# A change to a kernel

A Trainium2 kernel in raw Bass. Each change is traced through the code before it is run; then its result is given, and at the end why.

## The inputs

From the reference program:

~~~python
kernel_name = 'mk_flamingo_gated_d4_seqx_r4_1551c4'
~~~

The reference program's inputs, by name, type and shape:

~~~text
x: float32 [2, 1024, 256]
ctx_1024: float32 [2, 77, 256]
mask_BxS2_bf1: bool [2, 77]
g_xattn: float32 [4]
g_ffn: float32 [4]
L0_xattn_fm_w: float32 [16, 16]
L0_xattn_fm_b: float32 [16]
L0_xattn_fc_w: float32 [256, 512]
L0_xattn_fc_b: float32 [256]
L0_ffn_wg_red: float32 [16, 256]
L0_ffn_wg: float32 [8, 16]
L0_ffn_w1: float32 [8, 256, 1024]
L0_ffn_b1: float32 [8, 1024]
L0_ffn_w2: float32 [8, 1024, 256]
L0_ffn_b2: float32 [8, 256]
L1_xattn_W_lin: float32 [512, 256]
L1_xattn_b_lin: float32 [256]
L1_xattn_W_gate: float32 [512, 256]
L1_xattn_b_gate: float32 [256]
L1_ffn_gate_w: float32 [8, 256]
L1_ffn_w_gate: float32 [8, 256, 352]
L1_ffn_w_up: float32 [8, 256, 352]
L1_ffn_w_down: float32 [8, 352, 256]
L1_ffn_sw_gate: float32 [256, 352]
L1_ffn_sw_up: float32 [256, 352]
L1_ffn_sw_down: float32 [352, 256]
L1_ffn_shared_gate_w: float32 [1, 256]
L2_xattn_WQ: float32 [16, 256, 64]
L2_xattn_WK: float32 [16, 256, 64]
L2_xattn_WV: float32 [16, 256, 64]
L2_xattn_WO: float32 [1024, 256]
L2_ffn_w1: float32 [1024, 256]
L2_ffn_conv_w: float32 [1024, 1, 3]
L2_ffn_conv_b: float32 [1024]
L2_ffn_w2: float32 [256, 1024]
L3_xattn_g_x: float32 [256]
L3_xattn_b_x: float32 [256]
L3_xattn_g_l: float32 [256]
L3_xattn_b_l: float32 [256]
L3_xattn_Wq: float32 [256, 1024]
L3_xattn_Wkv: float32 [256, 2048]
L3_xattn_Wout: float32 [1024, 256]
L3_xattn_g_o: float32 [256]
L3_xattn_b_o: float32 [256]
L3_ffn_cn_w1: float32 [256, 256]
L3_ffn_cn_b1: float32 [256]
L3_ffn_cn_w2: float32 [256, 128]
L3_ffn_cn_b2: float32 [128]
L3_ffn_cn_w3: float32 [128, 64]
L3_ffn_cn_b3: float32 [64]
L3_ffn_cn_w4: float32 [64, 1]
L3_ffn_cn_b4: float32 [1]
L3_ffn_gc_w1: float32 [256, 128]
L3_ffn_gc_b1: float32 [128]
L3_ffn_gc_w2: float32 [128, 64]
L3_ffn_gc_b2: float32 [64]
L3_ffn_gc_w3: float32 [64, 1]
L3_ffn_gc_b3: float32 [1]
L3_ffn_adaptive_range: float32 [1]
~~~

## The kernel

This version passes the check below. Parts that the changes do not touch are left out, as marked.

~~~python
from contextlib import ExitStack
import numpy as np
import concourse.bass as bass
from concourse import mybir
F32 = mybir.dt.float32
BF16 = mybir.dt.bfloat16
U8 = mybir.dt.uint8
U32 = mybir.dt.uint32
ALU = mybir.AluOpType
ACT = mybir.ActivationFunctionType
AX = mybir.AxisListType
P = 128
B, S, D = 2, 1024, 256
T = B * S
NT = T // P
NB = T // 512
KD = D // P
C = 77
# ... lines 19 to 28 left out
TS = 256
# ... lines 30 to 32 left out
DH = 64
KV = C + S
NKT = -(-KV // P)
KL = KV - (NKT - 1) * P
MAGIC = float(3 * 2 ** 22)
NEG = -1.0e30
EPS_LN = 1e-5
ALL_STAGES = (0, 1, 2, 3, 4, 5, 6, 7)
def build(nc, A, out, stages=ALL_STAGES):
    ctx = ExitStack()
    with ctx:
        def sb(name, shape, dt=F32):
            return ctx.enter_context(nc.sbuf_tensor(name, shape, dt))
        def sem(name):
            return ctx.enter_context(nc.semaphore(name))
        X = sb("x_res", [P, NT, D])
        XN = sb("xn_tok", [P, NT, D])
        XNT = sb("xn_feat", [P, KD, T])
        CT = sb("ctx_feat", [P, KD, B * C])
        CX = sb("ctx_tok", [C, B, D])
        ident = sb("ident", [P, P])
        identb = sb("identb", [P, P], BF16)
        ones = sb("ones", [P, P])
        gates = sb("gates", [P, 8])
        tg = sb("tg", [P, 8])
        sgn = sb("sgn", [P, 4])
        lnst = sb("lnst", [P, NT, 6])
        lnmv = sb("lnmv", [P, NT, 2])
# ... lines 61 to 71 stand in the diff
            words = n if dt == F32 else n // 2
            v = region[0:rows, at:at + words]
            if dt != F32:
                v = v.bitcast(dt)
            if len(shape) == 2:
                v = v.rearrange("p (a b) -> p a b", a=shape[0])
            if len(shape) == 3:
                v = v.rearrange("p (a b c) -> p a b c", a=shape[0], b=shape[1])
            return v
# ... lines 81 to 162 left out
        xnf = XN[:, :, :].rearrange("p a b -> p (a b)")
        s5_q1f = [cut(AR, 4096 + D * i, D) for i in range(2)]
        s5_q1 = cut(AR, 4608, 2, D, dt=BF16)
        s5_hp = [cut(xnf, 1028 * i, S + 2) for i in range(2)]
        s5_cw = cut(small, 256, HID2 // P, 4)
        s5_n = cut(small, 288, 16)
# ... lines 169 to 191 stand in the diff
        s7_w4 = cut(WO, 832, 1, rows=64)
        s7_w4b = cut(WO, 840, P, rows=64)
        s7_g1 = cut(WO, 1000, KD, P)
        s7_g2 = cut(WO, 1256, 64)
# ... lines 196 to 213 left out
        const_in = sem("const_in")
        stage_end = sem("stage_end")
# ... lines 216 to 229 stand in the diff
        dn_mm, dn_add = sem("dn_mm"), sem("dn_add")
        op0_sb, gv_sb = sem("op0_sb"), sem("gv_sb")
# ... lines 232 to 241 left out
        t5_tr, t5_q, t5_q2, t5_tr2, t5_q2t, t5_o, t5_add = (
            sem("t5_tr"), sem("t5_q"), sem("t5_q2"), sem("t5_tr2"), sem("t5_q2t"), sem("t5_o"), sem("t5_add"))
# ... lines 244 to 250 stand in the diff
        n7_mm, n7_act, n7_dve = sem("n7_mm"), sem("n7_act"), sem("n7_dve")
# ... lines 252 to 265 left out
        def meet(eng, s):
            eng.drain().then_inc(stage_end, 1)
            eng.wait_ge(stage_end, 4 * ends[s])
        ln_no = {}
# ... lines 270 to 276 stand in the diff
                xn_no[ln_no[s] + j] = m
# ... lines 278 to 282 left out
        at_no = {s: i for i, s in enumerate(x for x in stages if x in (0, 4))}
# ... lines 284 to 291 stand in the diff
            def ld(dst, src, s):
                sp.dma_start(dst, src).then_inc(s, 16)
            for b in range(4):
                ld(X[:, 4 * b:4 * b + 4, :], A["x"].rearrange("(t p) d -> p t d", p=P)[:, 4 * b:4 * b + 4, :], const_in)
# ... lines 296 to 301 left out
            def before(s):
                i = stages.index(s)
                if i >= 2:
                    sp.wait_ge(stage_end, 4 * (i - 1))
            def now(s):
                i = stages.index(s)
                if i >= 1:
                    sp.wait_ge(stage_end, 4 * i)
            def vo_trip(s):
# ... lines 311 to 313 left out
                for u in range(4):
                    b, half = u // 2, u % 2
                    sp.wait_ge(vo_sb, B * H * a + 8 * (u + 1))
# ... lines 317 to 358 left out
            for s in stages:
# ... lines 360 to 396 left out
                elif s == 5:
                    ld(s5_w1, A["s5_w1t"].rearrange("(k p) n -> p k n", p=P), w_in[5])
# ... lines 399 to 414 stand in the diff
                                     (s7_w3, A["s7_w3"]), (s7_w4, A["s7_w4"]),
# ... lines 416 to 418 left out
            sp.wait_ge(stage_end, 4 * len(stages))
            for b in range(4):
                sp.dma_start(out.rearrange("(t p) d -> p t d", p=P)[:, 4 * b:4 * b + 4, :], X[:, 4 * b:4 * b + 4, :]).then_inc(out_done, 16)
            sp.wait_ge(out_done, 64)
        @block.tensor
        def _(pe):
            def mm(o, lhsT, rhs, start=True, stop=True, **kw):
                return pe.matmul(o, lhsT, rhs, start=start, stop=stop, **kw)
            def layer_norm(n, tr):
                for g in range(4):
                    pe.wait_ge(ln_xn, NT * xn_no[n] + 4 * g + 4)
# ... lines 430 to 538 left out
            def expert_tiles(st):
                n_up = HID0 // P if st == 1 else 3
                wts = s1_w if st == 1 else s3_w
                def turn(i):
# ... lines 543 to 545 left out
                    for k in range(KD):
                        for j in range(SUB):
                            c0 = k * TS + j * P
# ... lines 549 to 551 left out
                for i in range(SLOTS[st] + 1):
                    if i < SLOTS[st]:
# ... lines 554 to 556 left out
                        for m in range(n_up):
# ... lines 558 to 563 left out
                            else:
                                rows = I1C[m]
                                for half in range(2):
                                    for k in range(KD):
                                        c0 = half * I1 + m * P
# ... lines 569 to 614 left out
            def stage3():
# ... lines 616 to 626 left out
                for i in range(NB + 1):
                    if i < NB:
# ... lines 629 to 631 left out
                        for m, rows in enumerate(I1C):
# ... lines 633 to 635 left out
                            for half in range(2):
                                for k in range(KD):
                                    c0 = half * I1 + m * P
# ... lines 639 to 654 left out
            def stage2():
# ... lines 656 to 675 left out
                for t in range(NT):
# ... lines 677 to 679 left out
                    for k in range(4):
                        src = XNT if k < 2 else s2_wct
                        last = mm(PS[:, 6 + t % 2, :], src[:, k % 2, t * P:(t + 1) * P], s2_w[:, k], start=(k == 0), stop=(k == 3))
                    last.then_inc(x2_mm, 1)
            def stage5():
                pe.wait_ge(q5_n, 1)
                mm(PS[:, 0, 0:2], ones[:, :], s5_n[:, 0:2]).then_inc(q5_s, 1)
                for t in range(NT):
# ... lines 688 to 690 left out
                    bank = PS[:, 1 + t % 3, :].bitcast(BF16)
# ... lines 692 to 697 left out
                for b in range(B):
                    for m in range(8):
# ... lines 700 to 705 left out
                        for half in range(2):
                            for k in range(KD):
                                c0 = b * S + half * 512
# ... lines 709 to 713 left out
                    for i in range(10):
# ... lines 715 to 721 left out
                        if 1 <= i <= 8:
# ... lines 723 to 726 left out
                            bank = PS[:, u % 2, :].bitcast(BF16)
# ... lines 728 to 738 left out
            def stage6():
                layer_norm(ln_no[6] + 1, tr_no[6])
                pe.wait_ge(cn6_x, 1)
                for k in range(KD):
                    for b in range(B):
# ... lines 744 to 820 stand in the diff
                pe.wait_ge(m7, 1)
# ... lines 822 to 871 left out
        def _(act):
            chain = [0]
            def link(ins):
                chain[0] += 1
                ins.then_inc(act_chain, 1)
                act.wait_ge(act_chain, chain[0])
# ... lines 878 to 985 left out
            def stage5():
                layer_norm(ln_no[5])
                for t in range(NT):
                    act.wait_ge(q5_tr, t + 1)
                    act.activation(s5_qt[:, :, t * P:(t + 1) * P], PS[:, 1 + t % 3, :].bitcast(BF16)[:, 0:D].rearrange("p (k n) -> p k n", k=KD), ACT.Copy).then_inc(q5_t, 1)
                    if t % 4 == 3:
                        g = t // 4
                        act.activation(s5_srow[:, g * 512:(g + 1) * 512], PS[:, 4 + g, :], ACT.Copy).then_inc(q5_r, 1)
                for b in range(B):
                    for m in range(9):
                        n = 8 * b + m
                        if m < 8:
# ... lines 998 to 1000 left out
                            act.activation(s5_y[:, m], s5_hp[n % 2][:, 1:S + 1], ACT.Identity, bias=s5_cw[:, m, 3:4], scale=s5_cw[:, m, 1:2]).then_inc(h5_y0, 1)
# ... lines 1002 to 1004 left out
                    for i in range(9):
                        t = 8 * b + i
                        if i < 8:
# ... lines 1008 to 1010 left out
                            act.activation(s5_q2[:, t % 2], s5_q2f[t % 2], ACT.Copy, bias=-MAGIC).then_inc(t5_q2, 1)
                        if i >= 1:
                            u = t - 1
                            act.wait_ge(t5_tr2, u + 1)
                            if u >= 2:
# ... lines 1016 to 1022 stand in the diff
                act.wait_ge(ln_var, n0 + 3)
                act.activation(lnsd[0:C, 0:B], lnve[0:C, 0:B], ACT.Sqrt).then_inc(ln_std, 1)
                act.wait_ge(cn6_tr, 1)
                for k in range(KD):
                    last = act.activation(s6_cnt[:, k], PS[:, k, 0:B * C], ACT.Identity, bias=s6_gb[:, 1, k:k + 1], scale=s6_gb[:, 0, k:k + 1])
# ... lines 1028 to 1068 stand in the diff
                act.wait_ge(gc7_mm, 1)
                act.activation(s7_gh1, PS[:, 0, 0:B], ACT.Gelu, bias=s7_b[:, 4:5]).then_inc(gc7, 1)
                act.wait_ge(gc7_mm, 2)
                act.activation(s7_gh2[0:64], PS[0:64, 1, 0:B], ACT.Gelu, bias=s7_b[0:64, 5:6]).then_inc(gc7, 1)
                act.wait_ge(gc7_mm, 3)
                act.activation(s7_gf, PS[:, 2, 0:B], ACT.Sigmoid, bias=s7_b[:, 7:8]).then_inc(gc7, 1)
# ... lines 1075 to 1102 left out
        def _(pool):
# ... lines 1104 to 1108 left out
            for st in zeroed:
                n = SLOTS[st] * SUB
                pool.dma_start(xs_dram[st].rearrange("(p a) d -> p a d", p=P), zero[:, :].unsqueeze(1).broadcast_to([P, n, D])).then_inc(zero_out, 16)
            def expert_tiles(st):
# ... lines 1113 to 1124 left out
                for t in range(NT):
                    for j in range(top):
                        dst = XN[:, t, :] if j == 0 else s3_y2[:, t]
                        pool.indirect_dma_start(dst, None, ys_dram[st], bass.IndirectOffsetOnAxis(ap=pos_i[:, j, t:t + 1], axis=0))\
                            .then_inc(per["yg_in", st], 16)
# ... lines 1130 to 1135 stand in the diff
            chain = [0]
            def link(ins):
                chain[0] += 1
                ins.then_inc(dve_chain, 1)
                dve.wait_ge(dve_chain, chain[0])
            def layer_norm(n, tr=None, src=X, gb=None):
# ... lines 1142 to 1147 left out
                dve.tensor_scalar(lnve[:, :], lnmv[:, :, 1], EPS_LN, None, ALU.add).then_inc(ln_var, 1)
                dve.wait_ge(ln_std, n + 1)
                link(dve.reciprocal(lnrs[:, :], lnsd[:, :]))
                for t in range(NT):
                    dve.tensor_scalar(XN[:, t, :], src[:, t, :], lnmv[:, t, 0:1], lnrs[:, t:t + 1], ALU.subtract, ALU.mult).then_inc(ln_xn, 1)
                if tr is None:
                    dve.wait_ge(ln_xn, NT * (xn_no[n] + 1))
# ... lines 1155 to 1412 left out
            def stage5():
# ... lines 1414 to 1443 left out
                for b in range(B):
                    for m in range(9):
                        n = 8 * b + m
                        if m < 8:
# ... lines 1448 to 1450 left out
                            dve.tensor_tensor(s5_hp[n % 2][:, 1:S + 1], PS[:, 2 * (n % 2):2 * (n % 2) + 2, :].rearrange("p a n -> p (a n)"),
                                              s5_srow[:, b * S:(b + 1) * S], ALU.mult).then_inc(h5_hp, 1)
                        if m >= 1:
# ... lines 1454 to 1457 left out
                            dve.scalar_tensor_tensor(out=y, in0=s5_hp[u % 2][:, 2:S + 2], scalar=s5_cw[:, m - 1, 2:3], in1=y, op0=ALU.mult, op1=ALU.add).then_inc(h5_y1, 1)
                    for i in range(10):
# ... lines 1460 to 1473 left out
                        if i >= 2:
                            u = t - 2
                            link(dve.tensor_scalar(s5_o2[:, u:u + 1], s5_o2[:, u:u + 1], tg[:, 6:7], None, ALU.mult))
                            dve.wait_ge(t5_o, u + 1)
# ... lines 1478 to 1484 stand in the diff
                for b in range(B):
                    last = dve.bn_stats(lnst[0:C, b, :], CX[:, b, :])
# ... lines 1487 to 1490 left out
                dve.tensor_scalar(lnve[0:C, 0:B], lnmv[0:C, 0:B, 1], EPS_LN, None, ALU.add).then_inc(ln_var, 1)
                link(dve.tensor_copy(s6_mbf, s6_mb))
                link(dve.tensor_scalar(s6_mbf, s6_mbf, -1.0, -NEG, ALU.add, ALU.mult))
                dve.wait_ge(ln_std, n0 + 3)
                link(dve.reciprocal(lnrs[0:C, 0:B], lnsd[0:C, 0:B]))
# ... lines 1496 to 1563 stand in the diff
                dve.wait_ge(ln_fv, 4 * (tr_no[7] + 1))
                dve.wait_ge(w_in[7], 16 * 8)
                link(dve.tensor_reduce(s7_mean, XNT[:, :, :].rearrange("p k (b n) -> p k b n", b=B), AX.X, ALU.add))
                dve.tensor_scalar(s7_g3b, ones[0:64, :], s7_g3, None, ALU.mult)
                dve.tensor_scalar(s7_w4b, ones[0:64, :], s7_w4, None, ALU.mult)
                dve.tensor_scalar(s7_mean, s7_mean, 1.0 / S, None, ALU.mult).then_inc(m7, 1)
# ... lines 1570 to 1586 left out
                for t in range(NT):
                    dve.wait_ge(f7_tr, t + 1)
                    dve.scalar_tensor_tensor(out=X[:, t, :], in0=PS[:, t % 8, 0:D], scalar=tg[:, 7:8], in1=X[:, t, :], op0=ALU.mult, op1=ALU.add).then_inc(f7_add, 1)
            todo = {0: stage0, 1: stage1, 2: stage2, 3: stage3, 4: stage4, 5: stage5, 6: stage6, 7: stage7}
# ... lines 1591 to 1596 stand in the diff
def layouts(i):
# ... lines 1598 to 1678 left out
~~~

## The check

Each version is built for the chip and then run in the instruction-level simulator with its race detector on. The run must end, and the outputs must be finite and agree with the reference within bounds. A version can fail by a data race, a semaphore race, a deadlock, NaN or inf, wrong values, a read of memory that it has not written, or a refusal by the build. The simulator fills memory that was never written with NaN and refuses most reads of bytes that still belong to an earlier tile.

## Change 1, to the kernel above

~~~diff
--- before.py
+++ after.py
@@ -61,11 +61,13 @@
         lnve = sb("lnve", [P, NT])
         lnsd = sb("lnsd", [P, NT])
         lnrs = sb("lnrs", [P, NT])
-        WE = sb("w_even", [P, 10240])
+        WE = sb("w_even", [P, 9216])
         WO = sb("w_odd", [P, 8192])
         AR = sb("arena", [P, 16384])
         small = sb("small", [P, 640])
         zero = sb("zero_row", [P, D])
+        onesb = sb("onesb", [P, P], BF16)
+        OT = sb("out_feat", [P, 4, S])
         PS = ctx.enter_context(nc.psum_tensor("ps", [P, 8, 512], F32))
         def cut(region, at, *shape, rows=P, dt=F32):
             n = int(np.prod(shape))
@@ -169,23 +171,31 @@
         s5_am, s5_sc, s5_is = cut(small, 304, NT), cut(small, 320, NT), cut(small, 336, NT)
         s5_m2, s5_c2, s5_o2 = cut(small, 352, NT), cut(small, 368, NT), cut(small, 384, NT)
         s6_wout = cut(WE, 0, 8, D)
-        s6_wc = [[cut(WE, 2048 + 768 * i + 256 * j, KD, P) for j in range(3)] for i in range(2)]
-        s6_q = [cut(AR, 3280 * i, S) for i in range(2)]
-        s6_k = [cut(AR, 3280 * i + 1024, 1104) for i in range(2)]
-        s6_v = [cut(AR, 3280 * i + 2128, NKT, P) for i in range(2)]
-        s6_p = [cut(AR, 6560 + 1104 * i, 1104) for i in range(2)]
-        s6_pt = [cut(AR, 8768 + 1152 * i, NKT, P) for i in range(2)]
-        s6_o = [cut(AR, 11072 + 128 * i, P) for i in range(2)]
-        s6_ot = [cut(AR, 11328 + 128 * i, P) for i in range(2)]
-        s6_cn = cut(AR, 11584, B, D, rows=C)
-        s6_cnt = cut(AR, 12096, KD, B * C)
-        s6_mb = AR[0:1, 12416:12416 + 40].bitcast(U8)[:, 0:B * C]
-        s6_mbf = cut(AR, 12480, B * C, rows=1)
-        s6_out = XN
+        s6_wq, s6_wk, s6_wv = (cut(WE, 2048 * (i + 1), KD, 8 * P) for i in range(3))
+        s6_gob = cut(WE, 8192, 2, D)
+        s6_kx = [cut(WE, 8704 + 154 * i, 2, C) for i in range(2)]
+        s6_mkb = cut(WE, 9012, B, 2 * C, dt=BF16)
+        s6_p = [[cut(WO, 1536 + 1104 * (2 * i + h), 1104) for h in range(2)] for i in range(2)]
+        s6_q = [cut(WO, 5952 + 1024 * i, S) for i in range(2)]
+        s6_pt = [[cut(AR, 4608 * i + 2304 * h, NKT, 2 * P) for h in range(2)] for i in range(2)]
+        s6_k = [cut(AR, 9216 + 1024 * i, S) for i in range(2)]
+        s6_v = [cut(AR, 11264 + 1152 * i, NKT, P) for i in range(2)]
+        s6_r = [cut(AR, 13568 + 256 * i, 2 * P) for i in range(2)]
+        s6_rb = [cut(AR, 14080 + 256 * i, 4, DH) for i in range(2)]
+        s6_z = [cut(AR, 14592 + 512 * i, 2, D) for i in range(2)]
+        s6_cnt = cut(AR, 15616, KD, B * C)
+        s6_mb = AR[0:1, 15924:15924 + 40].bitcast(U8)[:, 0:B * C]
+        s6_mbf = cut(AR, 15968, B * C, rows=1)
+        s6_cn = cut(AR, 0, B, D, rows=C)
+        s6_ot = [cut(xnf, S * c, S) for c in range(4)] + [OT[:, c, :] for c in range(4)]
         s6_gb = cut(small, 400, 4, KD)
-        s6_gob = cut(WE, 3600, 2, D)
-        s6_mx, s6_sm, s6_rc = cut(small, 420, 2), cut(small, 424, 4), cut(small, 434, 2)
-        s6_sc = PS[:, 0:3, :].rearrange("p a n -> p (a n)")[:, 0:KV]
+        s6_cm, s6_nm = cut(small, 420, 2, 2), cut(small, 424, 2, 2)
+        s6_sm, s6_rc = cut(small, 428, 2, 4), cut(small, 436, 2, 4)
+        psf = PS[:, :, :].rearrange("p a n -> p (a n)")
+        s6_sc = [psf[:, 0:KV], psf[:, 5 * 512 - KV:5 * 512]]
+        s6_main = [psf[:, 0:S], psf[:, 3 * 512:3 * 512 + S]]
+        at2 = PS[:, 2, 0:C]
+        s6_both = bass.AP(tensor=at2.tensor, offset=at2.offset, ap=[at2.ap[0], [512 - C, 2], [1, C]])
         s7_w1 = cut(WO, 0, KD, D)
         s7_w2 = cut(WO, 512, KD, P)
         s7_w3 = cut(WO, 768, 64)
@@ -216,14 +226,14 @@
         memset_done = sem("memset_done")
         dve_chain = sem("dve_chain")
         act_chain = sem("act_chain")
-        wa_in = {s: sem(f"wa{s}_in") for s in (1, 3, 6)}
+        wa_in = {s: sem(f"wa{s}_in") for s in (1, 3)}
         w_in = [sem(f"w{s}_in") for s in range(8)]
         ln_var, ln_std, ln_xn = sem("ln_var"), sem("ln_std"), sem("ln_xn")
         ln_tr, ln_fa, ln_fv = sem("ln_tr"), sem("ln_fa"), sem("ln_fv")
         prep_mm, prep_sb = sem("prep_mm"), sem("prep_sb")
         vo_mm, vo_sb, vo_in = sem("vo_mm"), sem("vo_sb"), sem("vo_in")
         vo_out = [sem(f"vo_out{u}") for u in range(4)]
-        we_in = {(s, i): sem(f"we{s}_{i}_in") for s, i in ((3, 1), (6, 0), (6, 1))}
+        we_in = {(s, i): sem(f"we{s}_{i}_in") for s, i in ((3, 1),)}
         at_s, at_sub, at_exp, at_p = sem("at_s"), sem("at_sub"), sem("at_exp"), sem("at_p")
         at_tr, at_pta, at_ptv, at_o, at_add = (sem("at_tr"), sem("at_pta"), sem("at_ptv"), sem("at_o"), sem("at_add"))
         gt_mm, gt_sb = sem("gt_mm"), sem("gt_sb")
@@ -244,7 +254,8 @@
         c6_mm, c6_sb = sem("c6_mm"), sem("c6_sb")
         a6_s, a6_mx, a6_p, a6_tr, a6_o, a6_on = (
             sem("a6_s"), sem("a6_mx"), sem("a6_p"), sem("a6_tr"), sem("a6_o"), sem("a6_on"))
-        o6_tr, o6_t, o6_mm, o6_add = sem("o6_tr"), sem("o6_t"), sem("o6_mm"), sem("o6_add")
+        a6_rb, o6_mm, o6_z, o6_sd = sem("a6_rb"), sem("o6_mm"), sem("o6_z"), sem("o6_sd")
+        z6_in, m6_sb, g6_sb, x6_b = sem("z6_in"), sem("m6_sb"), sem("g6_sb"), sem("x6_b")
         q5_n, q5_s, q5_w, q5_r = sem("q5_n"), sem("q5_s"), sem("q5_w"), sem("q5_r")
         cn6_x, cn6_tr, cn6_f, a6_pta, a6_ptv = sem("cn6_x"), sem("cn6_tr"), sem("cn6_f"), sem("a6_pta"), sem("a6_ptv")
         m7, gc7_mm, gc7, f7_tr, f7_add = sem("m7"), sem("gc7_mm"), sem("gc7"), sem("f7_tr"), sem("f7_add")
@@ -270,7 +281,7 @@
         n = 0
         for s in stages:
             ln_no[s] = n
-            n += 1 if s != 6 else 4
+            n += 1 if s != 6 else 3
         xn_no, m = {}, 0
         for s in stages:
             for j in range(2 if s == 6 else 1):
@@ -284,8 +295,17 @@
         gt_no = {s: i for i, s in enumerate(x for x in stages if x in (1, 3))}
         up_base = {1: 0, 3: E0 * NB if 1 in stages else 0}
         dn_base = {1: 0, 3: NT if 1 in stages else 0}
-        def c6_done(g):
-            return 8 + min(g // 2, 120)
+        NU = 128
+        t6_no, t6_sb, done = {}, {}, {"act": 0, "dve": 0}
+        for u in range(NU + 2):
+            batch = [(4, u - 2)] if u >= 2 else []
+            batch += [(i, u - 1) for i in range(4)] if 1 <= u <= NU else []
+            batch += [("r", (u - 2) // 2)] if u % 2 == 0 and u >= 2 else []
+            for key in batch:
+                eng = "dve" if key[0] in (2, 3) else "act"
+                done[eng] += 1
+                t6_no[key] = len(t6_no)
+                t6_sb[t6_no[key]] = (eng, done[eng])
         block = ctx.enter_context(nc.Block())
         @block.sync
         def _(sp):
@@ -399,16 +419,13 @@
                     ld(s5_w2, A["s5_w2t"].rearrange("(m p) d -> p m d", p=P), w_in[5])
                     ld(s5_cw, A["s5_cw"], w_in[5])
                 elif s == 6:
+                    ld(s6_gb, A["s6_gb"], w_in[6])
+                    ld(s6_mb, A["mask"], w_in[6])
+                    ld(s6_gob, A["s6_gob"].partition_broadcast(P), w_in[6])
+                    ld(s6_wq, A["s6_wq"].rearrange("(k p) n -> p k n", p=P), w_in[6])
+                    ld(s6_wk, A["s6_wk"].rearrange("(k p) n -> p k n", p=P), w_in[6])
+                    ld(s6_wv, A["s6_wv"].rearrange("(k p) n -> p k n", p=P), w_in[6])
                     ld(s6_wout, A["s6_wout"].rearrange("(c p) d -> p c d", p=P), w_in[6])
-                    ld(s6_gb, A["s6_gb"], w_in[6])
-                    ld(s6_gob, A["s6_gob"].partition_broadcast(P), w_in[6])
-                    now(6)
-                    ld(s6_mb, A["mask"], w_in[6])
-                    for c in range(8):
-                        if c >= 2:
-                            sp.wait_ge(c6_mm, 16 * (c - 1))
-                        for j in range(3):
-                            ld(s6_wc[c % 2][j], A[("s6_wq", "s6_wk", "s6_wv")[j]].rearrange("(k p) n -> p k n", p=P)[:, :, c * P:(c + 1) * P], we_in[6, c % 2])
                 elif s == 7:
                     for dst, src in ((s7_w1, A["s7_w1"].rearrange("(k p) n -> p k n", p=P)),
                                      (s7_w2, A["s7_w2"].rearrange("(k p) n -> p k n", p=P)),
@@ -744,77 +761,121 @@
                         last = pe.transpose(PS[:, k, b * C:(b + 1) * C], s6_cn[:, b, k * P:(k + 1) * P], ident[0:C, 0:C])
                 last.then_inc(cn6_tr, 1)
                 pe.wait_ge(cn6_f, 1)
-                pe.wait_ge(w_in[6], 16 * 4)
-                def piece(n, j):
-                    c, b = divmod(n, 2)
-                    wq, wk, wv = s6_wc[c % 2]
-                    if b == 0 and j == 0:
-                        pe.wait_ge(we_in[6, c % 2], 48 * (c // 2 + 1))
-                    pe.wait_ge(c6_sb, 8 * n + j) if n or j else None
-                    if j < 5:
-                        w = wq if j < 2 else wk
+                pe.wait_ge(w_in[6], 16 * 7)
+                def piece(n, j, bank):
+                    b, c = divmod(n, 8)
+                    if j < 4:
+                        w = s6_wq if j < 2 else s6_wk
                         for k in range(KD):
-                            rhs = s6_cnt[:, k, b * C:(b + 1) * C] if j == 4 else XNT[:, k, b * S + (j % 2) * 512:b * S + (j % 2) * 512 + 512]
-                            last = mm(PS[:, 7, 0:C if j == 4 else 512], w[:, k], rhs, start=(k == 0), stop=(k == 1))
-                    else:
-                        for i in range(4 * (j - 5), min(4 * (j - 5) + 4, NKT)):
+                            c0 = b * S + (j % 2) * 512
+                            last = mm(PS[:, bank, :], w[:, k, c * P:(c + 1) * P], XNT[:, k, c0:c0 + 512], start=(k == 0), stop=(k == 1))
+                    elif j < 7:
+                        for i in range(4 * (j - 4), min(4 * (j - 4) + 4, NKT)):
                             for k in range(KD):
                                 lhs = XNT[:, k, b * S + i * P:b * S + (i + 1) * P] if i < 8 else s6_cnt[:, k, b * C:(b + 1) * C]
                                 rows = P if i < 8 else C
-                                last = mm(PS[0:rows, 7, (i % 4) * P:(i % 4 + 1) * P], lhs, wv[:, k], start=(k == 0), stop=(k == 1))
+                                last = mm(PS[0:rows, bank, (i % 4) * P:(i % 4 + 1) * P], lhs, s6_wv[:, k, c * P:(c + 1) * P],
+                                          start=(k == 0), stop=(k == 1))
+                    else:
+                        for k in range(KD):
+                            last = mm(PS[:, bank, 0:C], s6_wk[:, k, c * P:(c + 1) * P], s6_cnt[:, k, b * C:(b + 1) * C], start=(k == 0), stop=(k == 1))
                     last.then_inc(c6_mm, 1)
+                def scores(u):
+                    n, qt = divmod(u, 8)
+                    b = n // 8
+                    if qt == 0:
+                        pe.wait_ge(c6_sb, 8 * (n + 1))
+                    if u == 0:
+                        pe.wait_ge(m6_sb, 1)
+                    else:
+                        pe.wait_ge(a6_p, 2 * u)
+                    q0 = qt * P
+                    mm(s6_both, s6_q[n % 2][:, q0:q0 + P], s6_kx[n % 2], stop=False)
+                    mm(s6_both, onesb[:, :], s6_mkb[:, b].rearrange("p (h c) -> p h c", h=2), start=False).then_inc(a6_s, 1)
+                    for i in range(2):
+                        for h in range(2):
+                            r = 64 * h
+                            last = mm(PS[:, 3 * h + i, :], s6_q[n % 2][r:r + 64, q0:q0 + P], s6_k[n % 2][r:r + 64, i * 512:(i + 1) * 512])
+                    last.then_inc(a6_s, 1)
+                def bank_free(key):
+                    t = t6_no[key]
+                    if t >= 2:
+                        eng, count = t6_sb[t - 2]
+                        pe.wait_ge(a6_pta if eng == "act" else a6_ptv, count)
+                    return 5 + t % 2
+                def p_turn(u, i):
+                    pe.wait_ge(a6_p, 2 * u + (1 if i < 2 else 2))
+                    bank = bank_free((i, u))
+                    src = s6_p[u % 2][i // 2]
+                    for j in range(4):
+                        c0 = (i % 2) * 512 + j * P + (C if i >= 2 else 0)
+                        last = pe.transpose(PS[:, bank, j * P:(j + 1) * P], src[:, c0:c0 + P], ident[:, :])
+                    last.then_inc(a6_tr, 1)
+                def ctx_turn(u):
+                    bank = bank_free((4, u))
+                    pe.transpose(PS[0:C, bank, 0:P], s6_p[u % 2][0][:, S:KV], ident[:, :])
+                    pe.transpose(PS[0:C, bank, P:2 * P], s6_p[u % 2][1][:, 0:C], ident[:, :]).then_inc(a6_tr, 1)
+                def sums_turn(g):
+                    pe.wait_ge(a6_rb, g + 1)
+                    bank = bank_free(("r", g))
+                    for i in range(2):
+                        last = pe.transpose(PS[:, bank, i * P:(i + 1) * P], s6_rb[g % 2][:, 2 * i:2 * i + 2].rearrange("p h d -> p (h d)"), ident[:, :])
+                    last.then_inc(a6_tr, 1)
+                def weigh(g):
+                    n = g // 4
+                    pe.wait_ge(a6_pta, t6_sb[t6_no[4, 2 * g + 1]][1])
+                    pe.wait_ge(a6_ptv, t6_sb[t6_no[3, 2 * g + 1]][1])
+                    pe.wait_ge(c6_sb, 8 + min(2 * (g + 2), 8 * 15))
+                    if g >= 1:
+                        pe.wait_ge(a6_on, g)
+                    if (g - 1) % 32 >= 28 and g >= 1:
+                        pe.wait_ge(o6_z, 4 * ((g - 1) // 32) + (g - 1) % 32 - 27)
+                    for i in range(NKT):
+                        rows = P if i < NKT - 1 else C
+                        for h in range(2):
+                            r = 64 * h
+                            last = mm(PS[r:r + 64, 7, 0:2 * P], s6_v[n % 2][0:rows, i, r:r + 64], s6_pt[g % 2][h][0:rows, i], start=(i == 0), stop=(i == NKT - 1))
+                    last.then_inc(a6_o, 1)
+                def project(g):
+                    pe.wait_ge(a6_on, g + 1)
+                    pe.wait_ge(c6_sb, 8 + min(2 * (g + 3), 8 * 15))
+                    for i in range(2):
+                        q0 = 2 * P * (g % 4) + i * P
+                        for c in range(8):
+                            last = mm(PS[:, 7, i * D:(i + 1) * D], s6_ot[c][:, q0:q0 + P], s6_wout[:, c], start=(c == 0), stop=(c == 7))
+                    last.then_inc(o6_mm, 1)
                 for j in range(8):
-                    piece(0, j)
-                NU = 16
-                G = 16 * NU
-                for g in range(G + 4):
-                    if g < G:
-                        n, q, hh = g // 16, (g % 16) // 2, g % 2
-                        b, r = n % 2, 64 * (g % 2)
-                        if g % 16 == 0:
-                            pe.wait_ge(c6_sb, 8 * (n + 1))
-                        if g >= 1:
-                            pe.wait_ge(a6_p, g)
-                        for i, (c0, w) in enumerate(((0, 512), (512, 512), (1024, C))):
-                            last = mm(PS[:, i, 0:w], s6_q[n % 2][r:r + 64, q * P:(q + 1) * P], s6_k[n % 2][r:r + 64, c0:c0 + w], stop=(i < 2))
-                        last = mm(PS[:, 2, 0:C], ones[0:1, :], s6_mbf[:, b * C:(b + 1) * C], start=False)
-                        last.then_inc(a6_s, 1)
-                    if g % 2 == 0 and g >= 4:
-                        k = (g - 4) // 2
-                        pe.wait_ge(a6_on, k + 1)
-                        if c6_done(g):
-                            pe.wait_ge(c6_sb, c6_done(g))
-                        pe.transpose(PS[:, 7, 0:P], s6_o[k % 2], ident[:, :]).then_inc(o6_tr, 1)
-                    if g % 2 == 1 and g >= 5:
-                        k = (g - 5) // 2
-                        pe.wait_ge(o6_t, k + 1)
-                        mm(PS[:, 6, D:2 * D], s6_ot[k % 2], s6_wout[:, k // 16]).then_inc(o6_mm, 1)
-                    if g % 2 == 1 and g < G - 16:
-                        piece(g // 16 + 1, (g % 16) // 2)
-                    if 1 <= g <= G:
-                        u = g - 1
-                        pe.wait_ge(a6_p, u + 1)
-                        if u >= 1:
-                            pe.wait_ge(a6_pta, u)
-                            pe.wait_ge(a6_ptv, u)
-                        for i in range(NKT):
-                            rows = P if i < NKT - 1 else KL
-                            last = pe.transpose(PS[0:rows, 3 + i // 4, (i % 4) * P:(i % 4 + 1) * P], s6_p[u % 2][:, i * P:i * P + rows], ident[:, :])
-                        last.then_inc(a6_tr, 1)
-                    if 2 <= g <= G + 1:
-                        u = g - 2
-                        n, hh = u // 16, u % 2
-                        pe.wait_ge(a6_pta, u + 1)
-                        pe.wait_ge(a6_ptv, u + 1)
-                        if hh == 0 and u >= 2:
-                            pe.wait_ge(a6_on, u // 2)
-                        if hh == 1 and u >= 3:
-                            pe.wait_ge(o6_add, (u - 3) // 2 + 1)
-                        for i in range(NKT):
-                            rows = P if i < NKT - 1 else KL
-                            last = mm(PS[:, 6, 64 * hh:64 * hh + 64], s6_pt[u % 2][0:rows, i], s6_v[n % 2][0:rows, i, 64 * hh:64 * hh + 64],
-                                      start=(i == 0), stop=(i == NKT - 1))
-                        last.then_inc(a6_o, 1)
+                    piece(0, j, j)
+                for u in range(NU + 5):
+                    even = u % 2 == 0
+                    n, j = u // 8 + 1, u % 8
+                    if u < NU:
+                        scores(u)
+                    if 2 <= u < NU + 2:
+                        ctx_turn(u - 2)
+                    if 1 <= u <= NU:
+                        p_turn(u - 1, 0)
+                        p_turn(u - 1, 1)
+                    if even and n < 16:
+                        if u >= 4:
+                            pe.wait_ge(a6_on, u // 2 - 1)
+                        pe.wait_ge(c6_sb, 8 * n + j)
+                        if (u // 2 - 3) % 32 >= 28 and u >= 6:
+                            pe.wait_ge(o6_z, 4 * ((u // 2 - 3) // 32) + (u // 2 - 3) % 32 - 27)
+                        piece(n, j, 7)
+                    if not even and 3 <= u < NU + 3:
+                        weigh((u - 3) // 2)
+                    if 1 <= u <= NU:
+                        p_turn(u - 1, 2)
+                        p_turn(u - 1, 3)
+                    if even:
+                        if n < 16:
+                            pe.wait_ge(c6_sb, 8 * n + j + 1)
+                            piece(n, j + 1, 7)
+                        if 2 <= u <= NU:
+                            sums_turn((u - 2) // 2)
+                        if u >= 4 and (u // 2 - 2) % 32 >= 28:
+                            project(u // 2 - 2)
             def stage7():
                 layer_norm(ln_no[7], tr_no[7])
                 pe.wait_ge(w_in[7], 16 * 8)
@@ -1016,7 +1077,7 @@
                                 act.wait_ge(t5_o, u - 1)
                             act.activation(s5_q2t[:, u % 2], PS[:, u % 2, :].bitcast(BF16), ACT.Copy).then_inc(t5_q2t, 1)
             def stage6():
-                act.wait_ge(w_in[6], 16 * 4)
+                act.wait_ge(w_in[6], 16 * 7)
                 n0 = ln_no[6]
                 layer_norm(n0)
                 layer_norm(n0 + 1, tr_no[6], s6_gb)
@@ -1028,41 +1089,61 @@
                 last.then_inc(cn6_f, 1)
                 def piece(n, j):
                     act.wait_ge(c6_mm, 8 * n + j + 1)
-                    if j < 2:
-                        last = act.activation(s6_q[n % 2][:, j * 512:(j + 1) * 512], PS[:, 7, :], ACT.Copy, scale=DH ** -0.5)
-                    elif j < 4:
-                        last = act.activation(s6_k[n % 2][:, (j - 2) * 512:(j - 1) * 512], PS[:, 7, :], ACT.Copy)
+                    bank = j if n == 0 else 7
+                    if j == 1:
+                        last = act.activation(s6_q[n % 2][:, 512:S], PS[:, bank, :], ACT.Copy, scale=DH ** -0.5)
+                    elif j == 3:
+                        last = act.activation(s6_k[n % 2][:, 512:S], PS[:, bank, :], ACT.Copy)
+                    elif j == 5:
+                        last = act.activation(s6_v[n % 2][:, 4:8].rearrange("p a n -> p (a n)"), PS[:, bank, :], ACT.Copy)
                     else:
-                        last = act.activation(s6_k[n % 2][:, S:KV], PS[:, 7, 0:C], ACT.Copy)
+                        if n < 2:
+                            act.wait_ge(z6_in, 2)
+                        act.activation(s6_kx[n % 2][0:64, 0], PS[0:64, bank, 0:C], ACT.Copy)
+                        last = act.activation(s6_kx[n % 2][64:P, 1], PS[64:P, bank, 0:C], ACT.Copy)
                     last.then_inc(c6_sb, 1)
-                for j in range(5):
+                def turned(key):
+                    t = t6_no[key]
+                    act.wait_ge(a6_tr, t + 1)
+                    return 5 + t % 2
+                for j in range(1, 8, 2):
                     piece(0, j)
-                G = 256
-                for g in range(G + 4):
-                    if g < G:
-                        act.wait_ge(a6_mx, g + 1)
-                        if g >= 2:
-                            act.wait_ge(a6_tr, g - 1)
-                        if g >= 4 and g % 2 == 0:
-                            act.wait_ge(a6_on, (g - 4) // 2 + 1)
-                        act.activation(s6_p[g % 2][:, 0:KV], s6_sc, ACT.Exp, bias=s6_mx[:, g % 2:g % 2 + 1],
-                                       accum_out=s6_sm[:, g % 4:g % 4 + 1]).then_inc(a6_p, 1)
-                    if g % 2 == 0 and g >= 4:
-                        k = (g - 4) // 2
-                        act.wait_ge(o6_tr, k + 1)
-                        if k >= 2:
-                            act.wait_ge(o6_mm, k - 1)
-                        act.activation(s6_ot[k % 2], PS[:, 7, 0:P], ACT.Copy).then_inc(o6_t, 1)
-                    if g % 2 == 1 and g < G - 16 and (g % 16) // 2 < 5:
-                        piece(g // 16 + 1, (g % 16) // 2)
-                    if 1 <= g <= G:
-                        u = g - 1
-                        act.wait_ge(a6_tr, u + 1)
-                        if u >= 2:
-                            act.wait_ge(a6_o, u - 1)
-                        act.activation(s6_pt[u % 2][:, 0:4].rearrange("p a n -> p (a n)"), PS[:, 3, :], ACT.Copy).then_inc(a6_pta, 1)
-                act.wait_ge(ln_var, n0 + 4)
-                act.activation(lnsd[:, :], lnve[:, :], ACT.Sqrt).then_inc(ln_std, 1)
+                for u in range(NU + 5):
+                    even = u % 2 == 0
+                    n, j = u // 8 + 1, u % 8
+                    if 2 <= u < NU + 2:
+                        v = u - 2
+                        g, c0 = v // 2, (v % 2) * P
+                        bank = turned((4, v))
+                        for h in range(2):
+                            last = act.activation(s6_pt[g % 2][h][0:C, 8, c0:c0 + P], PS[0:C, bank, h * P:(h + 1) * P], ACT.Copy)
+                        last.then_inc(a6_pta, 1)
+                    if 1 <= u <= NU:
+                        v = u - 1
+                        g, c0 = v // 2, (v % 2) * P
+                        for i in range(2):
+                            bank = turned((i, v))
+                            if g >= 2:
+                                act.wait_ge(a6_o, g - 1)
+                            act.activation(s6_pt[g % 2][0][:, 4 * i:4 * i + 4, c0:c0 + P], PS[:, bank, :].rearrange("p (a n) -> p a n", a=4), ACT.Copy).then_inc(a6_pta, 1)
+                    if u < NU:
+                        g = u // 2
+                        for h in range(2):
+                            act.wait_ge(a6_mx, 2 * u + h + 1)
+                            act.activation(s6_p[u % 2][h][:, 0:KV], s6_sc[h], ACT.Exp, bias=s6_nm[:, u % 2, h:h + 1],
+                                           accum_out=s6_sm[:, g % 2, 2 * (u % 2) + h:2 * (u % 2) + h + 1]).then_inc(a6_p, 1)
+                    if even:
+                        if n < 16:
+                            piece(n, j + 1)
+                        if 2 <= u <= NU:
+                            g = (u - 2) // 2
+                            bank = turned(("r", g))
+                            act.activation(s6_r[g % 2], PS[:, bank, 0:2 * P], ACT.Copy).then_inc(a6_pta, 1)
+                        if u >= 4 and (u // 2 - 2) % 32 >= 28:
+                            g = u // 2 - 2
+                            t = 8 * (g // 32) + 2 * (g % 4)
+                            act.wait_ge(o6_z, 4 * (g // 32) + g % 32 - 27)
+                            act.activation(lnsd[:, t:t + 2], lnve[:, t:t + 2], ACT.Sqrt).then_inc(o6_sd, 1)
             def stage7():
                 layer_norm(ln_no[7], tr_no[7])
                 act.wait_ge(w_in[7], 16 * 8)
@@ -1130,6 +1211,12 @@
             for s in stages:
                 if s in (1, 3):
                     expert_tiles(s)
+                if s == 6:
+                    pool.memset(WE[:, 8704:9012], 0.0).then_inc(z6_in, 1)
+                    pool.memset(s6_mkb, 0.0).then_inc(z6_in, 1)
+                    pool.wait_ge(g6_sb, 1)
+                    pool.wait_ge(ln_xn, NT * (xn_no[ln_no[6]] + 1))
+                    pool.tensor_tensor(X[:, :, :], X[:, :, :], s6_gob[:, 1].unsqueeze(1).broadcast_to([P, NT, D]), ALU.add).then_inc(x6_b, 1)
                 meet(pool, s)
         @block.vector
         def _(dve):
@@ -1478,7 +1565,7 @@
                             dve.scalar_tensor_tensor(out=X[:, u, :], in0=PS[:, 2 + u % 2, 0:D], scalar=s5_o2[:, u:u + 1], in1=X[:, u, :],
                                                      op0=ALU.mult, op1=ALU.add).then_inc(t5_add, 1)
             def stage6():
-                dve.wait_ge(w_in[6], 16 * 4)
+                dve.wait_ge(w_in[6], 16 * 7)
                 n0 = ln_no[6]
                 layer_norm(n0)
                 layer_norm(n0 + 1, tr_no[6], XN, s6_gb)
@@ -1496,68 +1583,88 @@
                 for b in range(B):
                     last = dve.tensor_scalar(s6_cn[:, b], CX[:, b, :], lnmv[0:C, b, 0:1], lnrs[0:C, b:b + 1], ALU.subtract, ALU.mult)
                 last.then_inc(cn6_x, 1)
+                dve.wait_ge(z6_in, 2)
+                for h in range(2):
+                    last = dve.tensor_copy(s6_mkb[0:1].rearrange("p b (h c) -> p b h c", h=2)[:, :, h], s6_mbf.rearrange("p (b c) -> p b c", b=B))
+                last.then_inc(m6_sb, 1)
+                dve.tensor_scalar(s6_gob, s6_gob, tg[:, 3:4], None, ALU.mult).then_inc(g6_sb, 1)
                 def piece(n, j):
                     dve.wait_ge(c6_mm, 8 * n + j + 1)
-                    i0 = 4 * (j - 5)
-                    if j < 7:
-                        last = dve.tensor_copy(s6_v[n % 2][:, i0:i0 + 4].rearrange("p a n -> p (a n)"), PS[:, 7, :])
+                    bank = j if n == 0 else 7
+                    if j == 0:
+                        last = dve.tensor_scalar(s6_q[n % 2][:, 0:512], PS[:, bank, :], DH ** -0.5, None, ALU.mult)
+                    elif j == 2:
+                        last = dve.tensor_copy(s6_k[n % 2][:, 0:512], PS[:, bank, :])
+                    elif j == 4:
+                        last = dve.tensor_copy(s6_v[n % 2][:, 0:4].rearrange("p a n -> p (a n)"), PS[:, bank, :])
                     else:
-                        last = dve.tensor_copy(s6_v[n % 2][0:C, 8], PS[0:C, 7, 0:P])
+                        last = dve.tensor_copy(s6_v[n % 2][0:C, 8], PS[0:C, bank, 0:P])
                     last.then_inc(c6_sb, 1)
-                for j in range(5, 8):
+                def normed(g):
+                    t = 8 * (g // 32) + 2 * (g % 4)
+                    dve.wait_ge(o6_mm, 4 * (g // 32) + g % 32 - 27)
+                    for i in range(2):
+                        last = dve.bn_stats(lnst[:, t + i, :], PS[:, 7, i * D:(i + 1) * D])
+                    link(last)
+                    for i in range(2):
+                        last = dve.bn_aggr(lnmv[:, t + i, :], lnst[:, t + i, :])
+                    link(last)
+                    dve.tensor_scalar(lnve[:, t:t + 2], lnmv[:, t:t + 2, 1], EPS_LN, None, ALU.add)
+                    for i in range(2):
+                        last = dve.scalar_tensor_tensor(out=s6_z[g % 2][:, i], in0=PS[:, 7, i * D:(i + 1) * D], scalar=lnmv[:, t + i, 0:1],
+                                                        in1=s6_gob[:, 0], op0=ALU.subtract, op1=ALU.mult)
+                    last.then_inc(o6_z, 1)
+                def added(g):
+                    t = 8 * (g // 32) + 2 * (g % 4)
+                    no = 4 * (g // 32) + g % 32 - 27
+                    dve.wait_ge(x6_b, 1)
+                    dve.wait_ge(o6_sd, no)
+                    link(dve.reciprocal(lnrs[:, t:t + 2], lnsd[:, t:t + 2]))
+                    for i in range(2):
+                        dve.scalar_tensor_tensor(out=X[:, t + i, :], in0=s6_z[g % 2][:, i], scalar=lnrs[:, t + i:t + i + 1], in1=X[:, t + i, :],
+                                                 op0=ALU.mult, op1=ALU.add)
+                for j in range(0, 8, 2):
                     piece(0, j)
-                G = 256
-                for g in range(G + 4):
-                    if g < G:
-                        dve.wait_ge(a6_s, g + 1)
+                for u in range(NU + 6):
+                    even = u % 2 == 0
+                    n, j = u // 8 + 1, u % 8
+                    if even and 2 <= u <= NU:
+                        g = (u - 2) // 2
+                        dve.wait_ge(a6_p, 4 * g + 4)
+                        link(dve.reciprocal(s6_rc[:, g % 2], s6_sm[:, g % 2]))
                         if g >= 2:
-                            dve.wait_ge(a6_p, g - 1)
-                        dve.tensor_reduce(s6_mx[:, g % 2:g % 2 + 1], s6_sc, AX.X, ALU.max, negate=True).then_inc(a6_mx, 1)
-                    if g % 2 == 1 and g >= 5:
-                        k = (g - 5) // 2
-                        n = k // 8
-                        c, t = n // 2, 8 * (n % 2) + k % 8
-                        dve.wait_ge(o6_mm, k + 1)
-                        if c == 0:
-                            last = dve.tensor_copy(s6_out[:, t, :], PS[:, 6, D:2 * D])
-                        else:
-                            last = dve.tensor_tensor(s6_out[:, t, :], PS[:, 6, D:2 * D], s6_out[:, t, :], ALU.add)
-                        last.then_inc(o6_add, 1)
-                    if g % 2 == 1 and g < G - 16 and (g % 16) // 2 >= 5:
-                        piece(g // 16 + 1, (g % 16) // 2)
-                    if 1 <= g <= G:
-                        u = g - 1
-                        dve.wait_ge(a6_tr, u + 1)
-                        if u >= 2:
-                            dve.wait_ge(a6_o, u - 1)
-                        dve.tensor_copy(s6_pt[u % 2][:, 4:8].rearrange("p a n -> p (a n)"), PS[:, 4, :])
-                        dve.tensor_copy(s6_pt[u % 2][0:KL, 8], PS[0:KL, 5, 0:P]).then_inc(a6_ptv, 1)
-                    if g % 2 == 1 and 3 <= g <= G + 1:
-                        k = (g - 3) // 2
-                        dve.wait_ge(a6_o, 2 * k + 2)
-                        link(dve.reciprocal(s6_rc, s6_sm[:, 2 * (k % 2):2 * (k % 2) + 2]))
-                        if k >= 2:
-                            dve.wait_ge(o6_tr, k - 1)
-                        for hh in range(2):
-                            last = dve.tensor_scalar(s6_o[k % 2][:, 64 * hh:64 * hh + 64], PS[:, 6, 64 * hh:64 * hh + 64], s6_rc[:, hh:hh + 1], None, ALU.mult)
-                        last.then_inc(a6_on, 1)
-                dve.wait_ge(o6_add, G // 2)
-                for t in range(NT):
-                    last = dve.bn_stats(lnst[:, t, :], s6_out[:, t, :])
-                link(last)
-                for t in range(NT):
-                    last = dve.bn_aggr(lnmv[:, t, :], lnst[:, t, :])
-                link(last)
-                dve.tensor_scalar(lnve[:, :], lnmv[:, :, 1], EPS_LN, None, ALU.add).then_inc(ln_var, 1)
-                link(dve.tensor_scalar(s6_gob, s6_gob, tg[:, 3:4], None, ALU.mult))
-                dve.wait_ge(ln_std, n0 + 4)
-                link(dve.reciprocal(lnrs[:, :], lnsd[:, :]))
-                for t in range(NT):
-                    last = dve.tensor_scalar(s6_out[:, t, :], s6_out[:, t, :], lnmv[:, t, 0:1], lnrs[:, t:t + 1], ALU.subtract, ALU.mult)
-                link(last)
-                link(dve.tensor_tensor(s6_out[:, :, :], s6_out[:, :, :], s6_gob[:, 0].unsqueeze(1).broadcast_to([P, NT, D]), ALU.mult))
-                link(dve.tensor_tensor(s6_out[:, :, :], s6_out[:, :, :], s6_gob[:, 1].unsqueeze(1).broadcast_to([P, NT, D]), ALU.add))
-                link(dve.tensor_tensor(X[:, :, :], X[:, :, :], s6_out[:, :, :], ALU.add))
+                            dve.wait_ge(a6_tr, t6_no["r", g - 2] + 1)
+                        dve.tensor_copy(s6_rb[g % 2], s6_rc[:, g % 2].unsqueeze(2).broadcast_to([P, 4, DH])).then_inc(a6_rb, 1)
+                    if u < NU:
+                        dve.wait_ge(a6_s, 2 * u + 1)
+                        dve.tensor_reduce(s6_cm[:, u % 2], s6_both, AX.X, ALU.max, negate=True)
+                        dve.wait_ge(a6_s, 2 * u + 2)
+                        for h in range(2):
+                            m = s6_nm[:, u % 2, h:h + 1]
+                            link(dve.tensor_reduce(m, s6_main[h], AX.X, ALU.max, negate=True))
+                            dve.tensor_tensor(m, m, s6_cm[:, u % 2, h:h + 1], ALU.min).then_inc(a6_mx, 1)
+                    if even and n < 16:
+                        piece(n, j)
+                    if not even and 3 <= u < NU + 3:
+                        g = (u - 3) // 2
+                        bw, c = g // 32, (g // 4) % 8
+                        q0 = 2 * P * (g % 4)
+                        dve.wait_ge(a6_o, g + 1)
+                        dve.wait_ge(a6_pta, t6_sb[t6_no["r", g]][1])
+                        dve.tensor_tensor(s6_ot[c][:, q0:q0 + 2 * P], PS[:, 7, 0:2 * P], s6_r[g % 2], ALU.mult).then_inc(a6_on, 1)
+                    if 1 <= u <= NU:
+                        v = u - 1
+                        g, c0 = v // 2, (v % 2) * P
+                        for i in (2, 3):
+                            t = t6_no[i, v]
+                            dve.wait_ge(a6_tr, t + 1)
+                            if g >= 2:
+                                dve.wait_ge(a6_o, g - 1)
+                            dve.tensor_copy(s6_pt[g % 2][1][:, 4 * (i - 2):4 * (i - 2) + 4, c0:c0 + P], PS[:, 5 + t % 2, :].rearrange("p (a n) -> p a n", a=4)).then_inc(a6_ptv, 1)
+                    if even and u >= 4 and (u // 2 - 2) % 32 >= 28:
+                        normed(u // 2 - 2)
+                    if not even and u >= 5 and ((u - 1) // 2 - 2) % 32 >= 28:
+                        added((u - 1) // 2 - 2)
             def stage7():
                 layer_norm(ln_no[7], tr_no[7])
                 dve.wait_ge(ln_fa, 4 * (tr_no[7] + 1))
@@ -1591,6 +1698,7 @@
             dve.wait_ge(const_in, 16 * 10)
             dve.wait_ge(tanh_done, 1)
             dve.tensor_copy(identb[:, :], ident[:, :])
+            dve.tensor_copy(onesb[:, :], ones[:, :])
             for s in stages:
                 todo[s]()
                 meet(dve, s)
~~~

### Trace

1. Inventory.
- Buffers: `WE` 10240→9216 words; `onesb` (bf16) and `OT` [P,4,S] are new.
- Cuts: stage 6 is remapped over `WE`, `WO` 1536–8000, `AR`, `XN` and `small` 420–444. PSUM views are `s6_sc`, `s6_main` and `s6_both`.
- Semaphores: `wa_in[6]`, `we_in[6,*]`, `o6_tr`, `o6_t` and `o6_add` go. `a6_rb`, `o6_z`, `o6_sd`, `z6_in`, `m6_sb`, `g6_sb` and `x6_b` come.
- `ln_no` steps by 3 for stage 6. The `t6_no`/`t6_sb` tables are added.
- SP: seven loads, with `now(6)` removed.
- PE, ACT and DVE stage 6 are rewritten over u = 0..132/133.
- Pool: two memsets and one add on `X`.
- DVE start: a copy `ones`→`onesb`.

2. Space. Words: X, XN, XNT 12288; CT 308; CX 512; ident 128, identb 64, ones 128; gates, tg, sgn 20; lnst, lnmv and three ln vectors 176; WE 9216; WO 8192; AR 16384; small 640; zero 256; onesb 64; OT 4096. The sum is 52472 words = 209888 bytes, against about 208 KiB. The margin is about 2,900 bytes, and padding takes only tens. It fits unless an `sb` hides in 81–162.

3. Cuts. `WE`: wout 0–2048, wq/wk/wv 2048–8192, gob –8704, kx –9012, mkb –9166. `WO`: p 1536–5952, q –8000. `AR`: pt 0–9216, k –11264, v –13568, r –14080, rb –14592, z –15616, cnt –15924, mb –15964, mbf 15968–16122. These are disjoint. `s6_cn` at AR 0 overlaps pt, but PE reads it before `cn6_f`, and pt is first written at u=1. Visible s7 cuts in `WO` end at 1320. `s6_rc` now ends at 444 in `small`; whether an s7 cut sits there is in lines left out.

4. `ld(s6_mb, ...)` no longer follows `now(6)`. Can it hit stage 5's data at AR 15924? Visible stage 5 cuts in AR reach 4864; `s5_y`, `s5_q2f` and others are left out. This stays open. The same holds for `WE` above 4112 during stage 5. The count is seven loads against `16 * 7`, which agrees.

5. Score views. `s6_both` starts at flat 1024 and steps 435: bank 2 columns 0–76 and 435–511. Head 0 reads flat 0–1100; head 1 reads 1459–2559, context first. `p_turn` adds C for i≥2, and `ctx_turn` takes `S:KV` and `0:C`. The layouts match. The mask matmul has `start=False` over the same columns on all quadrants, so it accumulates. `onesb` times a row nonzero only in partition 0 gives the mask once. The other rows and the off-head halves of kx come from Pool memsets; ACT and DVE both `wait_ge(z6_in, 2)` before writing, and PE waits `m6_sb` and `c6_sb`.

6. Softmax. The reduce over `s6_both` fires at a6_s 2u+1, while PE writes banks 0, 1, 3 and 4, so there is no bank clash. `min` of negated maxima is right. `s6_cm` is read after a linked later reduce. ACT exp h=0 uses banks 0–2 while DVE reduces 3–4. PE's next scores wait `a6_p` 2u.

7. Turn tables. At u=1: (0..3,0) are t=0..3, banks 5,6,5,6. At u=2: (4,0), (0..3,1), r0 are t=4..9. PE, ACT and DVE program orders give the same sequence, with one increment each. `bank_free` waits for t−2, the same bank's last user. At u=128, r is 63; at u=129, (4,127). All are issued.

8. Bank 7. Piece(n,j) at even u waits `a6_on` u/2−1, that is weigh(u/2−2) issued at u−1, and `o6_z` for project(u/2−3). Weigh(g) at 2g+3 waits c6_sb 8+2(g+2): g+2 even trips have passed, so it is exact, and 60 trips cap at 120. Project(g) at 2g+4 waits 8+2(g+3), exact again. In round 0, ACT and DVE increment `c6_sb` in either order, but the first wait is for 8, all of them; afterwards each piece waits for the one before. No ambiguous wait.

9. Weigh writes PS[0:64,7] and PS[64:128,7] in interleaved groups. Does one start clear the other? The Trainium skill's PSUM page puts the zero region at bank × written quadrants; these are different quadrants. The two projections share quadrants, but run one after the other, and clearing bits keeps data.

10. Deadlock. On even u, PE sums_turn waits `a6_rb` (DVE's start of u) and t−2=(2,u−1) from DVE's end of u, which needs a6_tr already issued and a6_o from trip u−3. Piece j+1 needs DVE piece j, which needs only scores and piece j. Project needs ACT's piece and a6_on from u−1; DVE normed needs project; ACT sqrt needs normed. On odd u, weigh needs ACT's ctx copy from u and DVE's copy from u−1. No cycle. At the tail, project 63 is at u=130, normed 130, sqrt 130, added 131: all are within the loops.

11. Reuse. exp(u) overwrites p[u%2] after ACT waited for ctx turn u−2. pt waits a6_o g−1. rb waits turn r,g−2. v, q and kx of n+2 are produced behind PE's last reads of n. `s6_ot` for batch 1 begins at g=32, whose a6_o follows projects 28–31. PE completes matmuls in order, as the tensor page says.

12. Normalisation. `t` = 8·batch + 2(g%4), tiles 0–15. X + gob1 + (y−mean)·gob0·rstd matches the old formula, both gob rows scaled. Pool waits `g6_sb` and the first LN's `ln_xn`; DVE adds after `x6_b`. Pool touches SBUF only. `ln_var` has three increments in stage 6, agreeing with `n += 1 if s != 6 else 3`.

13. `dve.tensor_copy(onesb[:, :], ones[:, :])` is a new read: the waits before it are `const_in` 160 and `tanh_done` 1. Who writes `ones`? If Pool sets it under `memset_done`, DVE has no printed wait for it, and a wait on another engine, such as an ACT wait before tanh, would have to order it. The writer is in lines left out, so this is the riskiest access, together with the mask load. PE's own read of `onesb` is closed by `m6_sb`.

14. Weighing. Everything printed in stage 6 closes: banks, counters, layouts and tail. Among the places that rest on unseen lines are the writer of `ones`, the stage 5 map around AR 15924 and in `WE` above 4112, and `small` past 436. A missing order at any of them would likely show as a data race. No printed line proves a fault, so a pass is forecast with reserve. The riskiest access inside the new schedule is bank 7, closed by `a6_on`, `c6_sb` and `o6_z`.

Verdict before the run: it passes the check (chance of passing: 60 in 100).

### Result

The version passed the check. It also gave the right result on a Trainium2 chip.

## Why change 1 passed

A near version failed with a data race:

~~~text
PsumBankConflict: PSUM bank conflict (core 0): Activation READ(ps) and the earlier PE WRITE(ps) both use PSUM bank 7, partitions 0-31, and nothing orders them: the earlier instruction is PE instruction #5283 and engine Activation is only synchronized with PE instructions through #5272.
Prior Instruction I-8385 :  PE Matmult out=[dt.float32@ps_set+3840:[[4096, 128], [1, 256]]] in=[dt.float32@w_even_set:[[9216, 128], [1, 256]], dt.float32@xn_tok_set+128:[[4096, 128], [1, 128]]] start_tensor_calc=True stop_tensor_calc=False tile_size=(128, 128) tile_position=(0, 0) 
[cut]
~~~

From that version to this one:

~~~diff
--- before.py
+++ after.py
@@ -839,5 +839,5 @@
                 def project(g):
                     pe.wait_ge(a6_on, g + 1)
-                    pe.wait_ge(c6_sb, 8 + min(2 * (g + 2), 8 * 15))
+                    pe.wait_ge(c6_sb, 8 + min(2 * (g + 3), 8 * 15))
                     for i in range(2):
                         q0 = 2 * P * (g % 4) + i * P
~~~

The likeliest break is PSUM bank 7, shared by `piece`, `weigh` and `project`. On even u, PE issues `piece(n, j + 1, 7)`, two `sums_turn` transposes, then `project(u // 2 - 2)` into the same bank. ACT must first finish reading that piece. `project(g)` runs at u = 2g+4; by then g+3 even trips have each added 2 to the initial 8, so `8 + min(2 * (g + 3), 8 * 15)` is the exact count, capped after 60 trips.

The near version used `g + 2`, so that wait covered only the pieces up to u = 2g+2; the wait before `piece(n, j + 1, 7)` adds DVE's read of `piece(n, j, 7)`, but nothing covers ACT's read of the last piece. At g=28 that is 68 instead of 70. Its message fits: output 3840 = 7·512+256 is `i` = 1, and input `xn_tok_set+128` is `s6_ot[0]` at `q0` = 128, so g%4 = 0 and c = 0. Counting only matmuls and transposes, #5272 is likely the last matmul of `piece`; two transposes and eight matmuls of `i` = 0 then lead to #5283. The ACT instruction is likely `piece(8, 5)`, copying bank 7 to `s6_v`. The message does not name it.

The deciding rule is in the PSUM skill page: two engines on one bank and quadrant must be ordered. The message enforces it. The near version on a chip: not run.

The trace in hindsight. The forecast was right. Step 8 decided it: `Project(g) waits 8+2(g+3), exact again` is the very count the near version has one trip short. Recounted: 52472 words, 209888 bytes, about 2,900 to spare; turns t=4..9 at u=2; project 63 at u=130 and its add at 131. Steps 3, 4 and 13 rested on left-out lines: the `small` map past 436, the stage 5 buffers near AR 15924 and in `WE` above 4112, and the writer of `ones`. The simulator pass settles that its race detector finds no fault at any of them; the correct chip result agrees for that run only.

To carry over. When several producers share one PSUM bank and a wait is a formula of the trip number, count every increment issued up to that wait, including those of the same trip, and check that the bank's last reader on each other engine is covered.
